# A change to a kernel

A Trainium2 kernel in raw Bass. Each change is traced through the code before it is run; then its result is given, and at the end why.

## The inputs

From the reference program:

~~~python
kernel_name = 'mk_gnn_ffn_d1_gnn_r32_56d0f5'
~~~

The reference program's inputs, by name, type and shape:

~~~text
x: float32 [3125, 256]
src: int32 [53125]
dst: int32 [53125]
L0_gnn_W1a: float32 [256, 512]
L0_gnn_b1a: float32 [512]
L0_gnn_W1b: float32 [512, 512]
L0_gnn_b1b: float32 [512]
L0_gnn_W2a: float32 [512, 512]
L0_gnn_b2a: float32 [512]
L0_gnn_W2b: float32 [512, 256]
L0_gnn_b2b: float32 [256]
L0_gnn_eps1: float32 []
L0_gnn_eps2: float32 []
L0_ffn_Wg: float32 [256, 8]
L0_ffn_bg: float32 [8]
L0_ffn_W1: float32 [8, 256, 512]
L0_ffn_b1: float32 [8, 512]
L0_ffn_W2: float32 [8, 512, 256]
L0_ffn_b2: float32 [8, 256]
~~~

## The kernel

This version passes the check below. Parts that the changes do not touch are left out, as marked.

~~~python
from contextlib import ExitStack
import concourse.bass as bass
from concourse import mybir
F32 = mybir.dt.float32
F32R = mybir.dt.float32r
F16 = mybir.dt.float16
I32 = mybir.dt.int32
U8 = mybir.dt.uint8
ALU = mybir.AluOpType
ACT = mybir.ActivationFunctionType
AX_X = mybir.AxisListType.X
ds = bass.ds
P = 128
LN_EPS = 1e-5
DT = 16
NB = 8
IG = 7
SG = 5
BW = 4
UB = 3
def gnn_moe_kernel(nc, x, src, dst, W1a, b1a, W1b, b1b, W2a, b2a, W2b, b2b, eps1, eps2,
                   Wg, bg, W1, b1, W2, b2, out):
    N, D = x.shape
    H = W1a.shape[1]
    E = Wg.shape[1]
    EDGES = src.shape[0]
    TILES = -(-N // P)
    FULL = N // P
    TAIL = N - FULL * P
    NP = TILES * P
    KD, KH = D // P, H // P
    CHUNKS = -(-EDGES // P)
    CFULL = EDGES // P
    CTAIL = EDGES - CFULL * P
    CB = -(-CHUNKS // P)
    CLAST = CHUNKS - (CB - 1) * P
    ATILES = NP // DT
    ITEMS = CHUNKS + ATILES - 1
    IGROUPS = -(-ITEMS // (2 * IG)) * 2
    IPAD = IGROUPS * IG
    MC = TILES * DT
    SW = 2 * P
    STRIPS = -(-NP // SW)
    SLAST = NP - (STRIPS - 1) * SW
    BLKS = -(-TILES // BW)
    QG = TILES // SG
    DIRECT = 13
    BLOCKS = -(-(2 * N + E * (P - 1)) // (P * UB)) * UB
    RB = TILES + 1
    BTURNS = BLOCKS // UB
    BTURNS_MIN = -(-2 * N // (P * UB))
    RW = D + 1
    assert H == 512 and D == 256 and E == 8 and TAIL > 0 and CTAIL > 0 and CFULL == CHUNKS - 1
    assert TILES == QG * SG and BLKS * BW - TILES == BW - 1 and SLAST == P and MC <= 512
    assert CB == 4 and CLAST == 32 and ITEMS < IPAD and IGROUPS % 2 == 0 and IPAD <= 1024
    assert ATILES % 8 == 0 and NB * 512 == 4096 and IG + 1 == 8 and (SW // DT) % 2 == 0
    with ExitStack() as ctx:
        def sb(name, shape, dt=F32):
            return ctx.enter_context(nc.sbuf_tensor(name, shape, dt))
        def at(off, name, shape, dt=F32):
            off = -(-off // 32) * 32
            with ExitStack() as s_:
                if off:
                    s_.enter_context(nc.sbuf_tensor(f"{name}_below", [P, off], U8))
                return s_.enter_context(nc.sbuf_tensor(name, shape, dt))
        def S(name):
            return ctx.enter_context(nc.semaphore(name))
        a_d = nc.dram_tensor("a_d", [STRIPS, P, TILES, SW], F32).ap()
        g_d = nc.dram_tensor("g_d", [TILES, P, 2 * H], F32).ap()
        rows_d = nc.dram_tensor("rows_d", [(E * RB + 1) * P, RW], F32).ap()
# ... lines 71 to 81 left out
        before = sb("before", [P, P])
        expert_id = sb("expert_id", [P, BW, E])
        row_of = sb("row_of", [P, 1])
        region = sb("region", [P, E])
        block_row = sb("block_row", [P, BLOCKS])
        fill = sb("fill", [P, RW])
        stats = sb("stats", [P, TILES, 6])
        mv = sb("mv", [P, TILES, 2])
        ln = sb("ln", [P, 6, TILES])
        per_expert = sb("per_expert", [P, 5, E])
        blocks_i = sb("blocks_i", [P, E], I32)
        ends_i = sb("ends_i", [P, E], I32)
        turns = sb("turns", [P, 2])
        turns_i = sb("turns_i", [P, 1], I32)
        real = sb("real", [P, 1])
        block_expert = sb("block_expert", [P, BLOCKS])
        block_pos = sb("block_pos", [P, 2, BLOCKS])
        block_pos_i = sb("block_pos_i", [P, BLOCKS], I32)
        block_expert_i = sb("block_expert_i", [P, BLOCKS], I32)
        dest = sb("dest", [P, BLOCKS])
        dest_i = sb("dest_i", [P, UB], I32)
        XPO = DIRECT * 2 * H * 4
        RING = XPO + TILES * 2 * D * 4
        Z3 = RING + 3 * 2 * SG * SW * 4
        X2 = Z3 + 38912
        assert TILES * 2 * H * 4 <= RING
        o = 0
        pick_m = at(o, "pick_m", [P, 2, IG, MC], F16)
        o += 2 * IG * MC * 2
        pick_s = at(o, "pick_s", [P, 2, IG, P], F16)
        o += 2 * IG * P * 2
        edge_k, edge_h, edge_l = (at(o + k * CB * P * 2, f"edge_{c}", [P, CB, P], F16) for k, c in enumerate("khl"))
        o += 3 * CB * P * 2
        from_c = at(o, "from_c", [P, CB, IPAD], F16)
# ... lines 116 to 121 left out
        o += IPAD * 2 + 16
        col_h = at(o, "col_h", [P, MC], F16)
        o += MC * 2
        ones_h = at(o, "ones_h", [P, 2], F16)
# ... lines 126 to 128 left out
        o += IPAD * 4
        key_part, key, src_low = (at(o + k * IPAD * 4, n, [P, IPAD]) for k, n in enumerate(("key_part", "key", "src_low")))
        o += 3 * IPAD * 4
        assert IPAD * 4 % 32 == 0 and o <= XPO
        o = X2 - 18432
        edge_s, edge_d, e1, e2, e3 = (at(o + k * CB * P * 4, n, [P, CB, P], I32)
                                      for k, n in enumerate(("edge_s", "edge_d", "e1", "e2", "e3")))
        o += 5 * CB * P * 4
        next_d = at(o, "next_d", [P, CB], I32)
        chunk_id = at(o + 32, "chunk_id", [P, CB])
        span_c = at(o + 64, "span_c", [P, 3, CB])
# ... lines 140 to 179 left out
        slot = at(o, "slot", [P, 2, TILES])
        slot_i = at(o + 224, "slot_i", [P, 2, TILES], I32)
        o += 448
        block_cmp = at(o, "block_cmp", [P, 2, BLOCKS, E])
        o += 2 * BLOCKS * E * 4
        assert o <= X2 - 4608
        we1 = at(0, "we1", [P, E, KD, H])
# ... lines 187 to 190 left out
        o += UB * RW * 4
        yb = at(o, "yb", [P, UB, D])
        o += UB * D * 4
        xbT = at(o, "xbT", [P, KD, P])
        o += KD * P * 4
        w_now = [at(o + u * KD * H * 4, f"w_now{u}", [P, KD, H]) for u in range(UB)]
        o += UB * KD * H * 4
        hbT = [at(o + u * KH * P * 4, f"hbT{u}", [P, KH, P]) for u in range(UB)]
        o += UB * KH * P * 4
        assert o <= RING
        psum = ctx.enter_context(nc.psum_tensor("psum", [P, 8 * 512], F32))
        bank = [psum[:, i * 512:(i + 1) * 512] for i in range(8)]
        NWEIGHTS = 13
        edges_in, pad_made, x_in, weights_in, consts = (
            S("edges_in"), S("pad_made"), S("x_in"), S("weights_in"), S("consts"))
        spans_made, cols_made, cols_read, counted, tables_made = (
            S("spans_made"), S("cols_made"), S("cols_read"), S("counted"), S("tables_made"))
        onehots, items_done, bank_free, evac = S("onehots"), S("items_done"), S("bank_free"), S("evac")
        strip_put = [S(f"strip_put{s}") for s in range(STRIPS)]
        stats_made, var_made, root_made, rstd_made, xn_made, xn_hi, xp_made = (
            S("stats_made"), S("var_made"), S("root_made"), S("rstd_made"), S("xn_made"), S("xn_hi"), S("xp_made"))
        ring_in = [S(f"ring_in{s}") for s in range(3)]
        ring_used, diag_made = S("ring_used"), S("diag_made")
        aT_out, up, up_out, mid, mid_out, down, g_hi, g_lo = (
            S("aT_out"), S("up"), S("up_out"), S("mid"), S("mid_out"), S("down"), S("g_hi"), S("g_lo"))
        g_put = [S(f"g_put{j}") for j in range(2)]
        gp_in = [S(f"gp_in{q}") for q in range(QG)]
        xs_clear, xs_in, xs_biased = S("xs_clear"), S("xs_in"), S("xs_biased")
        a2T_out, w2b_done, x2_made, x2_var, x2_root, xn2_made, xn2_turned, xn2_out, gate_sum, gate_out = (
            S("a2T_out"), S("w2b_done"), S("x2_made"), S("x2_var"), S("x2_root"), S("xn2_made"), S("xn2_turned"),
# ... lines 221 to 225 left out
        block_in = [S(f"block_in{u}") for u in range(UB)]
        bx_turned, bx_out, w_copied, bh, bg_out, by, by_out, dest_made = (
            S("bx_turned"), S("bx_out"), S("w_copied"), S("bh"), S("bg_out"), S("by"), S("by_out"), S("dest_made"))
        block_put = [S(f"block_put{u}") for u in range(UB)]
        out_put = S("out_put")
        dve, act_s, pool_s = S("dve"), S("act_s"), S("pool_s")
        CP = [P] * (CB - 1) + [CLAST]
        def tiles_of(b):
            return range(b * BW, min(b * BW + BW, TILES))
        def width(b):
            return len(tiles_of(b)) * P
        def group_of(L, b, q):
            return (L * BLKS + b) * QG + q
        def after(L, b):
            return (L, b + 1) if b + 1 < BLKS else (L + 1, 0)
        def diag_of(b, q):
            return [t for t in tiles_of(b) if t // SG == q]
# ... lines 243 to 248 left out
        def strips_of(b):
            return range(2 * b, min(2 * b + 2, STRIPS))
        def staged_slot(t):
            return t - DIRECT if DIRECT <= t < FULL else None
        def middle_turns(engine):
            engine.wait_ge(blocks_made, 1)
            return engine.value_load(turns_i[0:1, 0:1], min_val=BTURNS_MIN - 2, max_val=BTURNS - 2)
        block = ctx.enter_context(nc.Block())
        @block.sync
        def _(sp):
# ... lines 259 to 267 left out
            sp.dma_start(xp_f[0:TAIL, FULL, 1, :], x[FULL * P:N, :]).then_inc(x_in, 16)
            with nc.allow_non_contiguous_dma(reason="biases as columns, one scalar for all partitions"):
                loads = [
                    (scale[:, 0:1], eps1.rearrange("(a b) -> a b", a=1).to_broadcast([P, 1])),
# ... lines 272 to 275 left out
                    (w2b[:, :, :], W2b.rearrange("(k p) n -> p k n", p=P)),
                    (wg[:, :, :], Wg.rearrange("(k p) n -> p k n", p=P)),
                    (b1a_c[:, :], b1a.rearrange("(k p) -> p k", p=P)),
                    (b2a_c[:, :], b2a.rearrange("(k p) -> p k", p=P)),
                    (b1_c[:, :, :], b1.rearrange("e (k p) -> p e k", p=P)),
                    (b1b_c[:, :], b1b.rearrange("(k p) -> p k", p=P)),
                    (b2b_all[:, :], b2b.rearrange("(a n) -> a n", a=1).to_broadcast([P, D])),
                    (bg_all[:, :], bg.rearrange("(a n) -> a n", a=1).to_broadcast([P, E])),
                ]
                assert len(loads) == NWEIGHTS
                for to, of in loads:
                    sp.dma_start(to, of).then_inc(weights_in, 16)
            sp.wait_ge(consts, 17)
            sp.dma_start(rows_d[E * RB * P:(E * RB + 1) * P, :], fill[:, :]).then_inc(fill_put, 16)
            def load_group(L, b, q):
                g = group_of(L, b, q)
                if g >= 3:
                    sp.wait_ge(ring_used, g - 2)
                if q == 0:
                    for s in strips_of(b):
                        sp.wait_ge(strip_put[s], 16)
                if width(b) == BW * P:
                    sp.dma_start(ring[:, g % 3, :, :, :].bitcast(F32),
                                 a_d[2 * b:2 * b + 2, :, q * SG:q * SG + SG, :].rearrange("u p s d -> p u s d")).then_inc(ring_in[g % 3], 16)
                else:
                    sp.dma_start(ring[:, g % 3, 0, :, 0:P].bitcast(F32), a_d[2 * b, :, q * SG:q * SG + SG, 0:P]).then_inc(ring_in[g % 3], 16)
            for s in range(STRIPS):
                sp.wait_ge(evac, min((s + 1) * (SW // DT), ATILES) // 2)
                w = SW if s < STRIPS - 1 else SLAST
                sp.dma_start(a_d[s, :, :, 0:w], strip[:, s % 2, :, 0:w].bitcast(F32)).then_inc(strip_put[s], 16)
            for s in range(STRIPS - 2, STRIPS):
                sp.wait_ge(strip_put[s], 16)
            def put_residual(b):
                sp.wait_ge(x2_made, b + 1)
                t0, n = b * BW, len(tiles_of(b))
                if n == BW:
                    sp.dma_start(out[t0 * P:(t0 + n) * P, :].rearrange("(t p) d -> p t d", p=P), xs[:, t0:t0 + n, :]).then_inc(out_put, 16)
                else:
                    sp.dma_start(out[t0 * P:N, :], xs[0:TAIL, t0, :]).then_inc(out_put, 16)
            for L in range(2):
                for b in range(BLKS):
                    for q in range(QG):
                        load_group(L, b, q)
                        if L == 1 and 1 <= b < BLKS - 1 and q == QG - 1:
                            put_residual(b - 1)
                        if (L, b, q) == (1, 0, 2):
# ... lines 322 to 341 left out
            def load_block(m, c):
                u = c % UB
                pos = sp.value_load(block_pos_i[0:1, ds(m * UB + c, 1)], min_val=0, max_val=E * RB)
                if c >= UB:
                    sp.wait_ge(bx_turned, m * UB + (c + 1 - UB))
                    sp.wait_ge(dest_made, m * UB + (c + 1 - UB))
                sp.dma_start(xb[:, u, :], rows_d.rearrange("(b p) r -> b p r", p=P)[ds(pos, 1), :, :]
                             .rearrange("b p r -> (b p) r")).then_inc(block_in[u], 16)
            sp.wait_ge(ends_made, 1)
            for e in range(E):
                end = sp.value_load(ends_i[0:1, e:e + 1], min_val=e * RB * P, max_val=e * RB * P + N)
                sp.dma_start(rows_d[ds(end, P), :], fill[:, :]).then_inc(fill_put, 16)
            middle = middle_turns(sp)
            for k in range(2):
                sp.wait_ge(scattered[k], 16 * 2 * sum(len(tiles_of(b)) for b in range(k, BLKS, 2)))
            sp.wait_ge(fill_put, 16 * (E + 1))
            for u in range(UB):
                load_block(0, u)
            with sp.Fori(0, middle + 1) as m:
                for u in range(UB):
                    load_block(m, UB + u)
        @block.gpsimd
        def _(pool):
            f32 = dict(allow_small_or_imprecise_dtypes=True)
            pool.memset(edge_s[0:CLAST, CB - 1, :], 0).then_inc(pad_made, 1)
            pool.memset(edge_d[0:CLAST, CB - 1, :], -1).then_inc(pad_made, 1)
            pool.memset(next_d[:, :], NP - 1).then_inc(pad_made, 1)
            pool.memset(xp_f[:, FULL, 1, :], 0.0).then_inc(pad_made, 1)
            pool.iota(chunk_id[:, :], [[P, CB]], base=0, channel_multiplier=1, **f32).then_inc(consts, 1)
            pool.iota(item_h[:, :], [[1, IPAD]], base=0, channel_multiplier=0, **f32).then_inc(consts, 1)
            pool.memset(ones_h[:, :], 1.0).then_inc(consts, 1)
            pool.memset(zero[:, :], 0.0).then_inc(consts, 1)
            pool.iota(item_neg[:, :], [[-512, IPAD]], base=0, channel_multiplier=0, **f32).then_inc(consts, 1)
            pool.iota(item_row[0:1, :], [[1, IPAD]], base=1, channel_multiplier=0, **f32).then_inc(consts, 1)
            pool.iota(col_h[:, :], [[1, MC]], base=0, channel_multiplier=0, **f32).then_inc(consts, 1)
            pool.memset(ones[:, :], 1.0).then_inc(consts, 1)
            pool.memset(ident[:, :], 0.0).then_inc(consts, 1)
            pool.iota(expert_id[:, :, :], [[0, BW], [1, E]], base=0, channel_multiplier=0, **f32).then_inc(consts, 1)
            pool.iota(block_row[:, :], [[P, BLOCKS]], base=0, channel_multiplier=0, **f32).then_inc(consts, 1)
            pool.iota(row_of[:, :], [[1, 1]], base=0, channel_multiplier=1, **f32).then_inc(consts, 1)
            pool.iota(region[:, :], [[RB * P, E]], base=0, channel_multiplier=0, **f32).then_inc(consts, 1)
            pool.memset(fill[:, 0:D], 0.0).then_inc(consts, 1)
            pool.iota(fill[:, D:D + 1], [[1, 1]], base=NP, channel_multiplier=1, **f32).then_inc(consts, 1)
            pool.wait_ge(consts, 15)
            pool.affine_select(out=ident[:, :], in_=ident[:, :], compare_op=ALU.not_equal, fill=1.0,
                               base=0, pattern=[[-1, P]], channel_multiplier=1).then_inc(consts, 1)
            pool.affine_select(out=before[:, :], in_=ones[:, :], compare_op=ALU.is_gt, fill=0.0,
                               base=0, pattern=[[1, P]], channel_multiplier=-1).then_inc(consts, 1)
            def split_x(t):
                pool.wait_ge(xn_hi, t + 1)
                pool.tensor_tensor(xp[:, t, 1, :], xp_f[:, t, 1, :], xp[:, t, 0, :].bitcast(F32), ALU.subtract).then_inc(xp_made, 1)
            for t in range(TILES):
                split_x(t)
            for t in range(DIRECT, FULL):
                j = staged_slot(t) % 2
                pool.wait_ge(g_lo, t + 1)
                pool.dma_start(g_d[t, :, :], g_st[:, j, :, :].rearrange("p k n -> p (k n)").bitcast(F32)).then_inc(g_put[j], 16)
            pool.wait_ge(down, TILES)
            pool.memset(xs[:, FULL, :], 0.0).then_inc(xs_clear, 1)
            pool.wait_ge(xs_in, 32)
            pool.tensor_tensor(xs[:, :, :], xs[:, :, :],
                               b2b_all[:, :].rearrange("p (t d) -> p t d", t=1).to_broadcast([P, TILES, D]),
                               ALU.add).then_inc(xs_biased, 1)
            for b in range(BLKS):
                k, n = b % 2, len(tiles_of(b))
                if b >= 2:
                    pool.wait_ge(scattered[k], 16 * 2 * BW * (b // 2))
                else:
                    pool.wait_ge(ring_used, group_of(1, 0, 0))
                pool.iota(rows[:, k, 0:n, D:D + 1], [[P, n], [0, 1]], base=b * BW * P, channel_multiplier=1, **f32).then_inc(rows_id, 1)
                pool.wait_ge(rows_id, b + 1)
                pool.wait_ge(slots_made, b + 1)
                for j, t in enumerate(tiles_of(b)):
                    r = P if t < FULL else TAIL
                    for c in range(2):
                        pool.indirect_dma_start(rows_d[:, :], bass.IndirectOffsetOnAxis(slot_i[0:r, c, t:t + 1], 0),
                                                rows[0:r, k, j, :], None).then_inc(scattered[k], 16)
            middle = middle_turns(pool)
            pool.wait_ge(out_put, 16 * BLKS)
            with pool.Fori(0, middle + 2) as n:
                for u in range(UB):
                    pool.wait_ge(by_out, n * UB + (u + 1))
                    pool.nop(nofuse=True)
                    pool.indirect_dma_start(out[:, :], bass.IndirectOffsetOnAxis(dest_i[:, u:u + 1], 0), yb[:, u, :], None,
                                            bounds_check=N - 1, oob_is_err=False,
                                            compute_op=ALU.add).then_inc(block_put[u], 16)
                    pool.wait_ge(block_put[u], n * 16 + 16)
        @block.scalar
        def _(act):
            C3 = (CB - 1) * P
            act.wait_ge(pad_made, 3)
            with nc.allow_non_contiguous_dma(reason="the first target of every chunk"):
                act.dma_start(next_d[:, 0:CB - 1], dst[P:P + C3 * P].rearrange("(b p e) -> p b e", p=P, e=P)[:, :, 0:1]
                              .rearrange("p b e -> p (b e)")).then_inc(edges_in, 16)
                act.dma_start(next_d[0:CLAST - 2, CB - 1:CB], dst[P + C3 * P:CFULL * P].rearrange("(p e) -> p e", e=P)[:, 0:1]).then_inc(edges_in, 16)
                act.dma_start(next_d[CLAST - 2:CLAST - 1, CB - 1:CB],
                              dst[CFULL * P:CFULL * P + 1].rearrange("(p e) -> p e", p=1)).then_inc(edges_in, 16)
            act.wait_ge(cols_made, 3)
            act.copy(src_low[:, :], psum[:, 2048:2048 + IPAD]).then_inc(cols_read, 1)
            act.wait_ge(var_made, 1)
            act.activation(ln[:, 1, :], ln[:, 0, :], ACT.Sqrt).then_inc(root_made, 1)
            end_of = [act.alloc_register(f"end_of{k}") for k in range(4)]
            end = act.alloc_register("end")
            def pair(p):
                return psum[:, (p % 4) * 1024:(p % 4) * 1024 + 1024].rearrange("p (t c) -> p t c", t=2)[:, :, 0:MC]
            def clear(p):
                act.copy(pair(p), zero[:, :].rearrange("p (a b) -> p a b", a=1).to_broadcast([P, 2, MC])).then_inc(bank_free, 1)
            def norm(t):
                act.activation(xp_f[:, t, 1, :], xp_f[:, t, 1, :], ACT.Identity,
                               bias=ln[:, 5, t:t + 1], scale=ln[:, 4, t:t + 1]).then_inc(xn_made, 1)
            def round_x(t):
                act.wait_ge(xn_made, t + 1)
                act.copy(xp[:, t, 0, :], xp_f[:, t, 1, :]).then_inc(xn_hi, 1)
            act.wait_ge(tables_made, 2)
            act.wait_ge(cols_read, 2)
            for p in range(NB // 2):
                clear(p)
            act.wait_ge(rstd_made, 1)
            for p in range(ATILES // 2):
                if p % 4 == 0:
                    act.load(end_of, ends[0:1, p:p + 4])
                s, c = 2 * p // (SW // DT), 2 * p % (SW // DT)
                if c == 0 and s >= 2:
                    act.wait_ge(strip_put[s - 2], 16)
                act.reg_alu(end, end_of[p % 4], 1, ALU.max)
                act.wait_ge(items_done, act.snap(end, min_val=1, max_val=IPAD))
                act.copy(strip[:, s % 2, :, c * DT:(c + 2) * DT].rearrange("p s (t d) -> p t s d", t=2),
                         pair(p).rearrange("p t (s d) -> p t s d", d=DT)).then_inc(evac, 1)
                if p + NB // 2 < ATILES // 2:
                    act.wait_ge(evac, p + 1)
                    clear(p)
                if p % 4 == 0 and p // 4 < TILES:
# ... lines 474 to 476 left out
            def take_sums(b):
                act.wait_ge(ring_used, group_of(0, b, QG))
                for f in range(KD):
                    act.copy(aT[:, f, 0:width(b)], bank[(b % 2) * KD + f][:, 0:width(b)]).then_inc(aT_out, 1)
            def relus(b, sem, to, bias, done):
                for m in range(KH):
                    act.wait_ge(sem, b * KH + m + 1)
                    act.activation(to[:, m, 0:width(b)], bank[4 + m][:, 0:width(b)], ACT.Relu, bias=bias[:, m:m + 1]).then_inc(done, 1)
            def round_g(b):
                for j, t in enumerate(tiles_of(b)):
                    act.wait_ge(down, t + 1)
                    n = staged_slot(t)
                    if n is None:
                        act.copy(gp[:, t, 0, :], bank[4 + j]).then_inc(g_hi, 1)
                    else:
                        if n >= 2:
                            act.wait_ge(g_put[n % 2], 16 * (n // 2))
                        act.copy(g_st[:, n % 2, 0, :], bank[4 + j]).then_inc(g_hi, 1)
# ... lines 495 to 500 left out
            def residual(b):
                act.wait_ge(ring_used, group_of(1, b, QG))
                if b:
                    act.wait_ge(w2b_done, b * BW)
                for f in range(KH):
                    act.activation(a2T[:, f, 0:width(b)], bank[(b % 2) * 4 + f][:, 0:width(b)], ACT.Relu,
                                   bias=b2a_c[:, f:f + 1]).then_inc(a2T_out, 1)
            def root(b):
                act.wait_ge(x2_var, b + 1)
                act.activation(ln[:, 1, b * BW:b * BW + len(tiles_of(b))], ln[:, 0, b * BW:b * BW + len(tiles_of(b))],
                               ACT.Sqrt).then_inc(x2_root, 1)
            def take_turned(b):
                n = len(tiles_of(b))
                act.wait_ge(xn2_turned, b + 1)
                for h in range(0, n, 2):
                    k = min(2, n - h)
                    act.copy(gT[:, h:h + k, :, :].rearrange("p j k n -> p (j k n)"),
                             bank[(b % 2) * 4 + 2 + h // 2][:, 0:k * D]).then_inc(xn2_out, 1)
# ... lines 519 to 522 left out
            def take_x(m, c):
                act.wait_ge(bx_turned, m * UB + (c + 1))
                act.copy(xbT[:, :, :], bank[3][:, 0:KD * P].rearrange("p (k n) -> p k n", k=KD)).then_inc(bx_out, 1)
            def gelu(m, c):
                u = c % UB
                e = act.value_load(block_expert_i[0:1, ds(m * UB + c, 1)], min_val=0, max_val=E - 1)
                act.wait_ge(bh, m * UB + (c + 1))
                if c >= UB:
                    act.wait_ge(by, m * UB + (c + 1 - UB))
                act.nop(nofuse=True)
                for k in range(KH):
                    act.activation(hbT[u][:, k, :], bank[u][:, k * P:k * P + P], ACT.Gelu,
                                   bias=b1_c[:, ds(e, 1), k:k + 1].rearrange("p e k -> p (e k)")).then_inc(bg_out, 1)
            middle = middle_turns(act)
            take_x(0, 0)
            take_x(0, 1)
            gelu(0, 0)
            for c in range(UB):
                take_x(0, c + 2)
                gelu(0, c + 1)
            with act.Fori(0, middle) as m:
                for c in range(UB, 2 * UB):
                    take_x(m, c + 2)
                    gelu(m, c + 1)
            take_x(middle, 2 * UB - 1)
            gelu(middle, 2 * UB - 2)
            gelu(middle, 2 * UB - 1)
        @block.tensor
        def _(pe):
            HALVES = ((0, 512), (512, IPAD - 512))
            pe.wait_ge(consts, 17)
            pe.wait_ge(spans_made, 1)
            for o_, n in HALVES:
                for b in range(CB):
                    mm = pe.matmul(psum[0:1, 3072 + o_:3072 + o_ + n], ones_h[0:CP[b], 0:1], from_c[0:CP[b], b, o_:o_ + n],
                                   start=(b == 0), stop=(b == CB - 1))
            for b in range(CB):
                mm = pe.matmul(psum[0:1, 3072 + IPAD:3072 + IPAD + ATILES], ones_h[0:CP[b], 0:1], begun[0:CP[b], b, :],
                               start=(b == 0), stop=(b == CB - 1))
            mm.then_inc(counted, 1)
            pe.wait_ge(spans_made, 2)
            for k, of in enumerate((edge_h, edge_k, edge_l)):
                for o_, n in HALVES:
                    for b in range(CB):
                        mm = pe.matmul(psum[:, k * 1024 + o_:k * 1024 + o_ + n], of[0:CP[b], b, :], in_c[0:CP[b], b, o_:o_ + n],
                                       start=(b == 0), stop=(b == CB - 1))
                mm.then_inc(cols_made, 1)
            reg = [pe.alloc_register(f"item{k}") for k in range(IG + 1)]
            turn = pe.alloc_register("turn")
            pe.wait_ge(tables_made, 2)
            with pe.Fori(0, IGROUPS // 2) as n:
                for h in range(2):
                    for k in range(0, IG + 1, 4):
                        pe.load(reg[k:k + 4], table[0:1, ds(n * 2 + h, 1), k:k + 4].rearrange("p g k -> p (g k)"))
                    pe.reg_alu(turn, reg[IG], 1, ALU.max)
                    pe.wait_ge(bank_free, pe.snap(turn, min_val=1, max_val=ATILES // 2))
                    pe.wait_ge(onehots, n * 2 + (h + 1))
                    for k in range(IG):
                        off = pe.snap(reg[k], min_val=0, max_val=(NB - 1) * 512)
                        pe.matmul(psum[:, ds(off, MC)], pick_s[:, h, k, :], pick_m[:, h, k, :], start=False, stop=False,
                                  skip_group_check=True).then_inc(items_done, 1)
            def sums(L, b, q):
                g, w, pieces = group_of(L, b, q), width(b), (xp, gp)[L]
                F = (KD, KH)[L]
                base = ((b % 2) * KD, (b % 2) * 4)[L]
                pe.wait_ge(ring_in[g % 3], 16 * (g // 3 + 1))
                if diag_of(b, q):
                    pe.wait_ge(diag_made, diag_upto[L, b, q])
                for s in range(q * SG, q * SG + SG):
                    mine = s in tiles_of(b)
                    for k in range(2):
                        for f in range(F):
                            last = s == TILES - 1 and k == 1
                            to, of = bank[base + f], pieces[:, s, k, f * P:f * P + P]
                            moving = (ring[:, g % 3, :, s % SG, :] if w == BW * P else ring[:, g % 3, 0, s % SG, 0:P])
                            mm = pe.matmul(to[:, 0:w], of, moving, start=(s == 0 and k == 0), stop=last and not mine)
                            if mine:
                                j = s - b * BW
                                mm = pe.matmul(to[:, j * P:j * P + P], of, diag_lo[:, (L * BLKS + b) % 2, j, :], start=False, stop=last)
                mm.then_inc(ring_used, 1)
            def up_product(b):
                pe.wait_ge(aT_out, (b + 1) * KD)
                pe.wait_ge(g_lo, b * BW)
                for m in range(KH):
                    for k in range(KD):
                        mm = pe.matmul(bank[4 + m][:, 0:width(b)], w1a[:, k, m * P:m * P + P], aT[:, k, 0:width(b)],
                                       start=(k == 0), stop=(k == KD - 1))
                    mm.then_inc(up, 1)
            def mid_product(b):
                pe.wait_ge(up_out, (b + 1) * KH)
                for m in range(KH):
                    for k in range(KH):
                        mm = pe.matmul(bank[4 + m][:, 0:width(b)], w1b[:, k, m * P:m * P + P], hT[:, k, 0:width(b)],
                                       start=(k == 0), stop=(k == KH - 1))
                    mm.then_inc(mid, 1)
            def down_product(b, js):
                pe.wait_ge(mid_out, (b + 1) * KH)
                for j in js:
                    if b * BW + j >= TILES:
                        continue
                    for k in range(KH):
                        mm = pe.matmul(bank[4 + j], h2T[:, k, j * P:j * P + P], w2a[:, k, :], start=(k == 0), stop=(k == KH - 1))
                    mm.then_inc(down, 1)
            pe.wait_ge(evac, ATILES // 2)
            pe.wait_ge(xp_made, TILES)
            pe.wait_ge(weights_in, 16 * NWEIGHTS)
# ... lines 629 to 653 left out
            def out_product(b):
                pe.wait_ge(a2T_out, (b + 1) * KH)
                for j, t in enumerate(tiles_of(b)):
                    for k in range(KH):
                        mm = pe.matmul(bank[(b % 2) * 4 + j // 2][:, (j % 2) * D:(j % 2) * D + D], a2T[:, k, j * P:j * P + P],
                                       w2b[:, k, :], start=(k == 0), stop=(k == KH - 1))
                    mm.then_inc(w2b_done, 1)
            def turn_rows(b):
                pe.wait_ge(xn2_made, b + 1)
                for j, t in enumerate(tiles_of(b)):
                    for k in range(KD):
                        mm = pe.transpose(bank[(b % 2) * 4 + 2 + j // 2][:, (j % 2) * D + k * P:(j % 2) * D + k * P + P],
                                          rows[:, b % 2, j, k * P:k * P + P], ident[:, :])
                mm.then_inc(xn2_turned, 1)
            def gate(b):
                n = len(tiles_of(b))
                pe.wait_ge(xn2_out, min((b + 1) * 2, 2 * BLKS - 1))
                for j in range(n):
                    for k in range(KD):
                        mm = pe.matmul(bank[(b % 2) * 4][:, j * E:j * E + E], gT[:, j, k, :], wg[:, k, :],
                                       start=(k == 0), stop=(k == KD - 1))
                mm.then_inc(gate_sum, 1)
            def place(b):
                pe.wait_ge(picked, b + 1)
                n = len(tiles_of(b))
                chosen = either[:, b * BW:b * BW + n, :].rearrange("p t e -> p (t e)")
                to = bank[(b % 2) * 4 + 1]
                pe.matmul(to[:, 0:n * E], before[:, :], chosen, start=True, stop=True)
                pe.matmul(to[:, BW * E:BW * E + n * E], ones[:, :], chosen, start=True, stop=True).then_inc(placed, 1)
            for b in range(BLKS - 2):
                if b >= 1:
# ... lines 685 to 707 left out
            def turn_x(m, c):
                u = c % UB
                pe.wait_ge(block_in[u], m * 16 + (c // UB + 1) * 16)
                for k in range(KD):
                    mm = pe.transpose(bank[3][:, k * P:k * P + P], xb[:, u, k * P:k * P + P], ident[:, :])
                mm.then_inc(bx_turned, 1)
            def first_product(m, c):
                u = c % UB
                pe.wait_ge(bx_out, m * UB + (c + 1))
                pe.wait_ge(w_copied, m * UB + (c + 1))
                if c >= UB:
                    pe.wait_ge(bg_out, m * (UB * KH) + (c + 1 - UB) * KH)
                for q in range(KH):
                    for k in range(KD):
                        mm = pe.matmul(bank[u][:, q * P:q * P + P], w_now[u][:, k, q * P:q * P + P], xbT[:, k, :],
                                       start=(k == 0), stop=(k == KD - 1))
                mm.then_inc(bh, 1)
            def second_product(m, c):
                u = c % UB
                e = pe.value_load(block_expert_i[0:1, ds(m * UB + c, 1)], min_val=0, max_val=E - 1)
                if c >= UB:
                    pe.wait_ge(by_out, m * UB + (c + 1 - UB))
                for k in range(KH):
                    pe.wait_ge(bg_out, m * (UB * KH) + (c * KH + k + 1))
                    mm = pe.matmul(bank[5 + u][:, 0:D], hbT[u][:, k, :], we2[:, ds(e, 1), k, :].rearrange("p e n -> p (e n)"),
                                   start=(k == 0), stop=(k == KH - 1))
                mm.then_inc(by, 1)
            def step(m, c):
                first_product(m, c + 1)
                turn_x(m, c + 2)
                second_product(m, c)
# ... lines 739 to 753 left out
        def _(v):
            made = [0]
            def then(ins):
                made[0] += 1
                ins.then_inc(dve, 1)
                v.wait_ge(dve, made[0])
            v.wait_ge(edges_in, 16 * 9)
            v.wait_ge(consts, 7)
            v.tensor_scalar(e1[:, 0:CB - 1, :], edge_d[:, 0:CB - 1, :], 4, None, ALU.arith_shift_right)
            v.tensor_scalar(e1[0:CLAST, CB - 1, :], edge_d[0:CLAST, CB - 1, :], 4, None, ALU.arith_shift_right)
# ... lines 764 to 800 left out
            then(v.tensor_scalar(table[one, :, IG:IG + 1], last_t, 1, None, ALU.arith_shift_right))
            v.tensor_scalar(table[one, :, IG:IG + 1], table[one, :, IG:IG + 1], 1, None, ALU.add).then_inc(tables_made, 1)
            then(v.tensor_tensor(row_ends[one, :], psum[one, 3072 + IPAD:3072 + IPAD + ATILES], item_row[one, 0:ATILES], ALU.add))
            odd = row_ends[one, :].rearrange("p (k t) -> p k t", t=2)[:, :, 1]
            then(v.tensor_scalar(ends[one, :], odd, -1.0, None, ALU.add))
            v.memset(ends[one, ATILES // 2 - 1:ATILES // 2], IPAD).then_inc(tables_made, 1)
            v.wait_ge(cols_made, 2)
            then(v.scalar_tensor_tensor(out=key_part[:, :], in0=psum[:, 0:IPAD], scalar=512.0, in1=item_neg[:, :],
                                        op0=ALU.mult, op1=ALU.add))
            v.tensor_tensor(key[:, :], key_part[:, :], psum[:, 1024:1024 + IPAD], ALU.add).then_inc(cols_read, 1)
            def rstd_of(lo, hi, roots, n_roots, made_sem):
                veps, root, rec, quo, rstd = (ln[:, k, lo:hi] for k in range(5))
# ... lines 813 to 816 left out
                then(v.tensor_tensor(veps, st[2], st[5], ALU.add))
                v.tensor_scalar(mean, mean, 0.5, None, ALU.mult)
                then(v.tensor_scalar(half_gap, half_gap, 0.5, None, ALU.mult))
                v.tensor_scalar(veps, veps, 1.0 / D, LN_EPS, ALU.mult, ALU.add)
                then(v.tensor_tensor(half_gap, half_gap, half_gap, ALU.mult))
                v.tensor_tensor(veps, veps, half_gap, ALU.add).then_inc(made_sem, 1)
                v.wait_ge(roots, n_roots)
                then(v.reciprocal(rec, root))
                then(v.tensor_tensor(quo, veps, rec, ALU.mult))
                then(v.tensor_tensor(quo, quo, root, ALU.add))
                then(v.tensor_scalar(quo, quo, 0.5, None, ALU.mult))
                then(v.reciprocal(rstd, quo))
            v.wait_ge(x_in, 32)
            for t in range(TILES):
                ins = v.bn_stats(stats[:, t, :], xp_f[:, t, 1, :])
            then(ins)
            rstd_of(0, TILES, root_made, 1, var_made)
            v.scalar_tensor_tensor(out=ln[:, 5, :], in0=mv[:, :, 0], scalar=-1.0, in1=ln[:, 4, :], op0=ALU.mult,
                                   op1=ALU.mult).then_inc(rstd_made, 1)
            def onehot_group(i, h):
                for k in range(IG):
                    v.tensor_scalar(pick_s[:, h, k, :], col_h[:, 0:P], src_low[:, ds(i + k, 1)], None, ALU.is_equal)
                    ins = v.tensor_scalar(pick_m[:, h, k, :], col_h[:, :], key[:, ds(i + k, 1)], None, ALU.is_equal)
                ins.then_inc(onehots, 1)
            v.wait_ge(cols_read, 2)
            for h in range(2):
                onehot_group(h * IG, h)
            with v.Fori(1, IGROUPS // 2) as n:
                for h in range(2):
                    v.wait_ge(items_done, n * (2 * IG) + (h - 1) * IG)
                    onehot_group(n * (2 * IG) + h * IG, h)
            v.wait_ge(weights_in, 16 * NWEIGHTS)
            then(v.tensor_scalar(scale[:, :], scale[:, :], 1.0, None, ALU.add))
            def diag(L, b, q):
                g = group_of(L, b, q)
                if diag_of(b, q):
                    v.wait_ge(ring_in[g % 3], 16 * (g // 3 + 1))
                for t in diag_of(b, q):
                    j = t - b * BW
                    here = ring[:, g % 3, j // 2, t % SG, (j % 2) * P:(j % 2) * P + P]
                    then(v.scalar_tensor_tensor(out=diag_f[:, :], in0=ident[:, :], scalar=scale[:, L:L + 1], in1=here.bitcast(F32),
                                                op0=ALU.mult, op1=ALU.add))
                    then(v.tensor_copy(here, diag_f[:, :]))
                    ins = v.tensor_tensor(diag_lo[:, (L * BLKS + b) % 2, j, :], diag_f[:, :], here.bitcast(F32), ALU.subtract)
                    ins.then_inc(diag_made, 1)
                    v.wait_ge(diag_made, diag_upto[L, b, q] - len(diag_of(b, q)) + diag_of(b, q).index(t) + 1)
            def rest_of_g(b):
                for j, t in enumerate(tiles_of(b)):
                    n = staged_slot(t)
                    v.wait_ge(g_hi, t + 1)
                    hi, lo = ((gp[:, t, k, :] for k in range(2)) if n is None else (g_st[:, n % 2, k, :] for k in range(2)))
                    v.tensor_tensor(lo, bank[4 + j], hi.bitcast(F32), ALU.subtract).then_inc(g_lo, 1)
            for q in range(QG):
# ... lines 870 to 884 left out
            def add_residual(b):
                if b == 0:
                    v.wait_ge(xs_biased, 1)
                for j, t in enumerate(tiles_of(b)):
                    if j % 2 == 0:
                        v.wait_ge(w2b_done, min(t + 2, TILES))
                    ins = v.tensor_tensor(xs[:, t, :], xs[:, t, :], bank[(b % 2) * 4 + j // 2][:, (j % 2) * D:(j % 2) * D + D], ALU.add)
                ins.then_inc(x2_made, 1)
                v.wait_ge(x2_made, b + 1)
# ... lines 894 to 906 left out
            def pick_block(b):
# ... lines 908 to 926 left out
                if b == BLKS - 1:
                    then(v.tensor_tensor(either[:, ts, :], first[:, ts, :], second[:, ts, :], ALU.add))
                    v.tensor_scalar(either[:, FULL, :], either[:, FULL, :], real[:, :], None, ALU.mult).then_inc(picked, 1)
                else:
                    v.tensor_tensor(either[:, ts, :], first[:, ts, :], second[:, ts, :], ALU.add).then_inc(picked, 1)
# ... lines 932 to 976 left out
            then(v.tensor_tensor(n_e, upto[:, TILES, :], region[:, :], ALU.subtract))
            then(v.tensor_scalar(blocks_i[:, :], n_e, float(P - 1), None, ALU.add))
            then(v.tensor_scalar(blocks_i[:, :], blocks_i[:, :], 7, None, ALU.arith_shift_right))
            then(v.tensor_copy(blocks_e, blocks_i[:, :]))
            then(v.tensor_tensor_scan(end_e, blocks_e, blocks_e, 0.0, ALU.add, ALU.bypass))
            v.tensor_scalar(row_e, end_e, float(P), None, ALU.mult)
            for n in range(BTURNS_MIN, BTURNS):
                then(v.scalar_tensor_tensor(out=turns[:, (n + 1) % 2:(n + 1) % 2 + 1], in0=end_e[:, E - 1:E], scalar=float(n * UB),
                                            in1=turns[:, n % 2:n % 2 + 1], op0=ALU.is_gt, op1=ALU.add))
            then(v.tensor_scalar(gap_e, blocks_e, -1.0, float(RB), ALU.mult, ALU.add))
            then(v.memset(gap_e[:, E - 1:E], float(E * RB)))
            for e in range(E):
                v.tensor_scalar(block_cmp[:, 0, :, e], block_row[:, :], row_e[:, e:e + 1], None, ALU.is_ge)
                ins = v.tensor_scalar(block_cmp[:, 1, :, e], block_row[:, :], row_e[:, e:e + 1], gap_e[:, e:e + 1],
                                      ALU.is_ge, ALU.mult)
            then(ins)
            v.tensor_reduce(block_expert[:, :], block_cmp[:, 0, :, 0:E - 1], AX_X, ALU.add)
            then(v.tensor_reduce(block_pos[:, 0, :], block_cmp[:, 1, :, :], AX_X, ALU.add))
            v.tensor_copy(block_expert_i[:, :], block_expert[:, :])
            v.tensor_copy(turns_i[:, :], turns[:, BTURNS % 2:BTURNS % 2 + 1])
            then(v.scalar_tensor_tensor(out=block_pos[:, 1, :], in0=block_row[:, :], scalar=1.0 / P, in1=block_pos[:, 0, :],
                                        op0=ALU.mult, op1=ALU.add))
            v.tensor_scalar(block_pos_i[:, :], block_pos[:, 1, :], float(E * RB), None, ALU.min).then_inc(blocks_made, 1)
            v.wait_ge(blocks_made, 1)
            def prepare(m, c):
                i, u = m * UB + c, c % UB
                v.wait_ge(block_in[u], m * 16 + (c // UB + 1) * 16)
                v.tensor_copy(dest[:, ds(i, 1)], xb[:, u, D:D + 1]).then_inc(dest_made, 1)
                e = v.value_load(block_expert_i[0:1, ds(i, 1)], min_val=0, max_val=E - 1)
                if c >= UB:
                    v.wait_ge(bh, m * UB + (c + 1 - UB))
                v.tensor_copy(w_now[u][:, :, :], we1[:, ds(e, 1), :, :].rearrange("p e k n -> p (e k) n")).then_inc(w_copied, 1)
            def take_y(m, c):
                i, u = m * UB + c, c % UB
                e = v.value_load(block_expert_i[0:1, ds(i, 1)], min_val=0, max_val=E - 1)
                v.wait_ge(dest_made, m * UB + (c + 1))
                if c >= UB:
                    v.wait_ge(block_put[u], m * 16 + (c // UB) * 16)
                v.tensor_copy(dest_i[:, u:u + 1], dest[:, ds(i, 1)])
                v.wait_ge(by, m * UB + (c + 1))
                v.tensor_tensor(yb[:, u, :], bank[5 + u][:, 0:D], b2_all[:, ds(e, 1), :].rearrange("p e d -> p (e d)"),
                                ALU.add).then_inc(by_out, 1)
            middle = middle_turns(v)
            v.wait_ge(expert1_in, 16)
            v.wait_ge(bias2_in, 16)
            for c in range(UB):
                prepare(0, c)
            for c in range(UB):
                prepare(0, c + UB)
                take_y(0, c)
            with v.Fori(0, middle) as m:
                for c in range(UB, 2 * UB):
                    prepare(m, c + UB)
                    take_y(m, c)
            for c in range(UB, 2 * UB):
                take_y(middle, c)
_INS = ['x', 'src', 'dst', 'L0_gnn_W1a', 'L0_gnn_b1a', 'L0_gnn_W1b', 'L0_gnn_b1b', 'L0_gnn_W2a', 'L0_gnn_b2a',
        'L0_gnn_W2b', 'L0_gnn_b2b', 'L0_gnn_eps1', 'L0_gnn_eps2', 'L0_ffn_Wg', 'L0_ffn_bg', 'L0_ffn_W1', 'L0_ffn_b1',
        'L0_ffn_W2', 'L0_ffn_b2']
def kernel(**inputs):
# ... lines 1037 to 1042 left out
    for name in _INS:
        a = _np.ascontiguousarray(inputs[name]).reshape(_np.shape(inputs[name]) or (1,))
        arrays[f"in_{name}_dram"] = a
        args.append(nc.dram_tensor(f"in_{name}_dram", a.shape, _mybir.dt.from_np(a.dtype), kind="ExternalInput").ap())
    shape = tuple(inputs["x"].shape)
    args.append(nc.dram_tensor("out_0_dram", shape, _mybir.dt.float32, kind="ExternalOutput").ap())
# ... lines 1049 to 1052 left out
~~~

## The check

Each version is built for the chip and then run in the instruction-level simulator with its race detector on. The run must end, and the outputs must be finite and agree with the reference within bounds. A version can fail by a data race, a semaphore race, a deadlock, NaN or inf, wrong values, a read of memory that it has not written, or a refusal by the build. The simulator fills memory that was never written with NaN and refuses most reads of bytes that still belong to an earlier tile.

## Change 1, to the kernel above

~~~diff
--- before.py
+++ after.py
@@ -15,6 +15,7 @@
 DT = 16
 NB = 8
 IG = 7
+POOLED = (1, 3, 5)
 SG = 5
 BW = 4
 UB = 3
@@ -100,6 +101,8 @@
         block_expert_i = sb("block_expert_i", [P, BLOCKS], I32)
         dest = sb("dest", [P, BLOCKS])
         dest_i = sb("dest_i", [P, UB], I32)
+        put_before = sb("put_before", [P, BTURNS, UB])
+        put_upto = sb("put_upto", [P, BLOCKS], I32)
         XPO = DIRECT * 2 * H * 4
         RING = XPO + TILES * 2 * D * 4
         Z3 = RING + 3 * 2 * SG * SW * 4
@@ -205,7 +208,7 @@
             S("edges_in"), S("pad_made"), S("x_in"), S("weights_in"), S("consts"))
         spans_made, cols_made, cols_read, counted, tables_made = (
             S("spans_made"), S("cols_made"), S("cols_read"), S("counted"), S("tables_made"))
-        onehots, items_done, bank_free, evac = S("onehots"), S("items_done"), S("bank_free"), S("evac")
+        onehots, onehots_p, items_done, bank_free, evac = S("onehots"), S("onehots_p"), S("items_done"), S("bank_free"), S("evac")
         strip_put = [S(f"strip_put{s}") for s in range(STRIPS)]
         stats_made, var_made, root_made, rstd_made, xn_made, xn_hi, xp_made = (
             S("stats_made"), S("var_made"), S("root_made"), S("rstd_made"), S("xn_made"), S("xn_hi"), S("xp_made"))
@@ -285,7 +288,7 @@
                 assert len(loads) == NWEIGHTS
                 for to, of in loads:
                     sp.dma_start(to, of).then_inc(weights_in, 16)
-            sp.wait_ge(consts, 17)
+            sp.wait_ge(consts, 19)
             sp.dma_start(rows_d[E * RB * P:(E * RB + 1) * P, :], fill[:, :]).then_inc(fill_put, 16)
             def load_group(L, b, q):
                 g = group_of(L, b, q)
@@ -382,7 +385,9 @@
             pool.iota(region[:, :], [[RB * P, E]], base=0, channel_multiplier=0, **f32).then_inc(consts, 1)
             pool.memset(fill[:, 0:D], 0.0).then_inc(consts, 1)
             pool.iota(fill[:, D:D + 1], [[1, 1]], base=NP, channel_multiplier=1, **f32).then_inc(consts, 1)
-            pool.wait_ge(consts, 15)
+            pool.iota(put_before[:, :, 0:1], [[16, BTURNS], [0, 1]], base=-16, channel_multiplier=0, **f32).then_inc(consts, 1)
+            pool.iota(put_before[:, :, 1:UB], [[16, BTURNS], [0, UB - 1]], base=0, channel_multiplier=0, **f32).then_inc(consts, 1)
+            pool.wait_ge(consts, 17)
             pool.affine_select(out=ident[:, :], in_=ident[:, :], compare_op=ALU.not_equal, fill=1.0,
                                base=0, pattern=[[-1, P]], channel_multiplier=1).then_inc(consts, 1)
             pool.affine_select(out=before[:, :], in_=ones[:, :], compare_op=ALU.is_gt, fill=0.0,
@@ -390,7 +395,20 @@
             def split_x(t):
                 pool.wait_ge(xn_hi, t + 1)
                 pool.tensor_tensor(xp[:, t, 1, :], xp_f[:, t, 1, :], xp[:, t, 0, :].bitcast(F32), ALU.subtract).then_inc(xp_made, 1)
-            for t in range(TILES):
+            def onehot_group(i, h):
+                for k in POOLED:
+                    ins = pool.tensor_scalar(pick_s[:, h, k, :], col_h[:, 0:P], src_low[:, i + k:i + k + 1], None, ALU.is_equal)
+                ins.then_inc(onehots_p, 1)
+            pool.wait_ge(cols_read, 2)
+            t = 0
+            for g in range(IGROUPS):
+                if g >= 2:
+                    pool.wait_ge(items_done, (g - 1) * IG)
+                onehot_group(g * IG, g % 2)
+                while t < TILES and CHUNKS + 2 * (4 * t + 2) + 2 <= (g + 1) * IG:
+                    split_x(t)
+                    t += 1
+            for t in range(t, TILES):
                 split_x(t)
             for t in range(DIRECT, FULL):
                 j = staged_slot(t) % 2
@@ -418,14 +436,29 @@
                                                 rows[0:r, k, j, :], None).then_inc(scattered[k], 16)
             middle = middle_turns(pool)
             pool.wait_ge(out_put, 16 * BLKS)
-            with pool.Fori(0, middle + 2) as n:
+            def add_rows(u):
+                pool.nop(nofuse=True)
+                pool.indirect_dma_start(out[:, :], bass.IndirectOffsetOnAxis(dest_i[:, u:u + 1], 0), yb[:, u, :], None,
+                                        bounds_check=N - 1, oob_is_err=False,
+                                        compute_op=ALU.add).then_inc(block_put[u], 16)
+            def other_expert(i, u):
+                landed = pool.value_load(put_upto[0:1, ds(i, 1)], min_val=1, max_val=16 * BTURNS)
+                pool.wait_ge(block_put[(u - 1) % UB], landed)
+            for u in range(UB):
+                pool.wait_ge(by_out, u + 1)
+                if u == 2:
+                    pool.wait_ge(block_put[0], 16)
+                if u:
+                    other_expert(u, u)
+                add_rows(u)
+            with pool.Fori(1, middle + 2) as n:
                 for u in range(UB):
                     pool.wait_ge(by_out, n * UB + (u + 1))
-                    pool.nop(nofuse=True)
-                    pool.indirect_dma_start(out[:, :], bass.IndirectOffsetOnAxis(dest_i[:, u:u + 1], 0), yb[:, u, :], None,
-                                            bounds_check=N - 1, oob_is_err=False,
-                                            compute_op=ALU.add).then_inc(block_put[u], 16)
-                    pool.wait_ge(block_put[u], n * 16 + 16)
+                    pool.wait_ge(block_put[(u - 2) % UB], n * 16 + (16 if u == 2 else 0))
+                    other_expert(n * UB + u, u)
+                    add_rows(u)
+            for u in range(UB):
+                pool.wait_ge(block_put[u], middle * 16 + 32)
         @block.scalar
         def _(act):
             C3 = (CB - 1) * P
@@ -550,7 +583,7 @@
         @block.tensor
         def _(pe):
             HALVES = ((0, 512), (512, IPAD - 512))
-            pe.wait_ge(consts, 17)
+            pe.wait_ge(consts, 19)
             pe.wait_ge(spans_made, 1)
             for o_, n in HALVES:
                 for b in range(CB):
@@ -577,6 +610,7 @@
                     pe.reg_alu(turn, reg[IG], 1, ALU.max)
                     pe.wait_ge(bank_free, pe.snap(turn, min_val=1, max_val=ATILES // 2))
                     pe.wait_ge(onehots, n * 2 + (h + 1))
+                    pe.wait_ge(onehots_p, n * 2 + (h + 1))
                     for k in range(IG):
                         off = pe.snap(reg[k], min_val=0, max_val=(NB - 1) * 512)
                         pe.matmul(psum[:, ds(off, MC)], pick_s[:, h, k, :], pick_m[:, h, k, :], start=False, stop=False,
@@ -835,7 +869,8 @@
                                    op1=ALU.mult).then_inc(rstd_made, 1)
             def onehot_group(i, h):
                 for k in range(IG):
-                    v.tensor_scalar(pick_s[:, h, k, :], col_h[:, 0:P], src_low[:, ds(i + k, 1)], None, ALU.is_equal)
+                    if k not in POOLED:
+                        v.tensor_scalar(pick_s[:, h, k, :], col_h[:, 0:P], src_low[:, ds(i + k, 1)], None, ALU.is_equal)
                     ins = v.tensor_scalar(pick_m[:, h, k, :], col_h[:, :], key[:, ds(i + k, 1)], None, ALU.is_equal)
                 ins.then_inc(onehots, 1)
             v.wait_ge(cols_read, 2)
@@ -993,6 +1028,10 @@
             v.tensor_reduce(block_expert[:, :], block_cmp[:, 0, :, 0:E - 1], AX_X, ALU.add)
             then(v.tensor_reduce(block_pos[:, 0, :], block_cmp[:, 1, :, :], AX_X, ALU.add))
             v.tensor_copy(block_expert_i[:, :], block_expert[:, :])
+            then(v.tensor_tensor(block_cmp[:, 0, 1:BLOCKS, 0], block_expert[:, 1:BLOCKS], block_expert[:, 0:BLOCKS - 1], ALU.not_equal))
+            then(v.scalar_tensor_tensor(out=block_cmp[:, 0, 1:BLOCKS, 1], in0=block_cmp[:, 0, 1:BLOCKS, 0], scalar=16.0,
+                                        in1=put_before[:, :, :].rearrange("p n u -> p (n u)")[:, 1:BLOCKS], op0=ALU.mult, op1=ALU.add))
+            v.tensor_scalar(put_upto[:, 1:BLOCKS], block_cmp[:, 0, 1:BLOCKS, 1], 1.0, None, ALU.max)
             v.tensor_copy(turns_i[:, :], turns[:, BTURNS % 2:BTURNS % 2 + 1])
             then(v.scalar_tensor_tensor(out=block_pos[:, 1, :], in0=block_row[:, :], scalar=1.0 / P, in1=block_pos[:, 0, :],
                                         op0=ALU.mult, op1=ALU.add))
~~~

### Trace

1. Hunks in order.
- `POOLED = (1, 3, 5)`: a set of one-hot indices.
- New SBUF `put_before` [P, BTURNS, UB] F32 and `put_upto` [P, BLOCKS] I32.
- New semaphore `onehots_p`.
- `consts` waits on sp and pe go 17 to 19. Pool gains two iotas and its own wait goes 15 to 17.
- Pool writes `pick_s` for k = 1, 3, 5, interleaved with `split_x`.
- The final accumulating DMAs into `out` are no longer fully serial; waits on `block_put[]` are partly loaded from `put_upto`.
- pe also waits `onehots_p`; the vector engine skips k in POOLED for `pick_s`.
- The vector engine makes `put_upto` through `block_cmp`.

2. Sizes. CB=4 and CLAST=32 give CHUNKS = 416. TILES is a multiple of 5 and is 1 mod 4; TILES = 25 fits `MC <= 512` (MC=400), so ATILES = 200, ITEMS = 615, IGROUPS = 88, IPAD = 616, which agrees with `ITEMS < IPAD`. BLOCKS is about 57, so the two new tensors add about 0.5 KiB per partition. Hidden allocations prevent a full total.

3. `consts`. Increments before the old wait: chunk_id, item_h, ones_h, zero, item_neg, item_row, col_h, ones, ident, expert_id, block_row, row_of, region, two for fill = 15. Two new iotas make 17, two `affine_select` make 19. The vector wait of 7 still ends at col_h, since the new iotas come last. The counts close.

4. Are `put_before` bytes ready for the vector read? The vector engine waits `items_done` in its one-hot loop; those come from pe, which waited `consts` 19. Ordered. Contents: u=0 gives 16n-16, u=1,2 give 16n; both slices together cover all elements.

5. One-hots on Pool. Operands are SBUF: `col_h` F16, a [P,1] F32 column of `src_low`, output F16; no PSUM is touched, which the Trainium skill's PSUM page forbids for GpSimd. `src_low` is written by act with `cols_read`; the other increment is the vector `key`, and Pool waits for 2. `col_h` is Pool's own and `consts` 17 was waited. The k sets {1,3,5} and {0,2,4,6} are disjoint and cover 0..6.

6. Reuse of the halves. Group g writes half g%2 after `items_done` >= (g-1)*7. g=2 waits 7, which is all of group 0; g=87 waits 602, groups 0..85. pe waits `onehots_p` >= n*2+h+1, that is g+1, and the single increment is on the last of Pool's three writes. The GPSIMD page says Pool cores may run apart between instructions; does the increment on the last write cover the first two? Each core handles its own 16 partitions in order, and completion joins all cores, so the increment of the third instruction covers the earlier ones. Closed.

7. Can interleaving `split_x` deadlock? `split_x(t)` waits `xn_hi` t+1, from `round_x(t)` on act inside the evacuation loop; its exact turn is in left-out lines. Act at pair p, the last pair apart, waits `ends[p]`, built as begun + (2p+2) - 1, at most CHUNKS + 2p+1. Pool calls `split_x(t)` only once CHUNKS + 2(4t+2) + 2 <= (g+1)*7. For p = 4t+2 the need is at most 416+8t+5, below 416+8t+6. t=0: bound 422, g=60 (427). t=12: bound 518, g=73 (518). t=24: bound 614, g=87 (616), while pair 98 needs at most 613. So Pool has already delivered every group act needs up to p=4t+2. The visible `if p % 4 == 0 and p // 4 < TILES` fits normalisation at 4t; the rounding turn is unseen, and the constant in the condition covers 4t+2. Pool is not needed elsewhere meanwhile: `xp_made` is waited by pe only after `evac` is complete. No printed line forms a cycle.

8. Startup cycle? Pool waits `cols_read` 2, which needs `cols_made`, which needs pe past `consts` 19; Pool has posted those before. Closed.

9. `put_upto` computation. `block_cmp[:, 0, 1:BLOCKS, 0]` overwrites bytes read by the `block_expert` reduce; the next reduce is wrapped in `then`, whose wait follows both, so the reads are over and `block_expert` is readable. not_equal gives 0/1; the next instruction computes 16*ne + put_before, behind `then`; the last clamps to at least 1 and converts. Its inputs are behind `then`. `put_upto` is followed on the same engine by a `then` and by the `blocks_made` increment, and Pool waits `blocks_made` in `middle_turns`. Column 0 is never written: is it read? Loads start at i=1 (`if u:`), and the loop starts at n*UB=3. Closed.

10. Values. i=1 (n=0,u=1): same expert 0 becomes 1, different 16, on `block_put[0]`. i=3 (n=1,u=0): 0 to 1 or 16 on `block_put[2]`, whose turn 0 total is 16. n=5,u=2: 80 or 96 on `block_put[1]`, whose total after block 16 is 96. Last turn: at most 16*BTURNS, the declared maximum. Every wanted value is reached by DMAs already issued, so no hang. The value 1 is a partial count under the DMA page's account of 16 separate increments, but it guards no data: only one DMA feeds the semaphore then.

11. Which accumulates overlap? Block i waits for i-2: u=0 waits `block_put[1]` >= 16n, u=1 waits `block_put[2]` >= 16n, u=2 waits `block_put[0]` >= 16n+16. All are block i-2. In the prologue u=2 waits `block_put[0]` 16. Block i-3 was waited by block i-1. So only i-1 may be in flight, and only for the same expert. The DMA page warns that an accumulate beside another access of the same bytes loses one. Do same-expert blocks share rows of `out`? One expert holds a token once if first and second choices differ (the pick is left out, unchanged), and fill rows carry ids >= NP, above `bounds_check=N - 1`. Turns past the real blocks have expert E-1 and only fill rows. The bytes are disjoint. A detector working on whole-tensor extents would object, but the two unordered scatters per tile into `rows_d[:, :]` would meet it too; that is indirect evidence, not for an accumulate.

12. Semaphore ambiguity on `block_put[u]`: the DMA of turn n on it is issued after that of turn n-1 has landed (block i-3 waited by i-1), so two never share it in flight.

13. `yb` and `dest_i` reuse. `take_y` waits `block_put[u]` >= 16*(m + c//UB) before writing dest_i[:, u] and yb[:, u]. For turn 1 it is 16, turn 0's DMA. It remains exact with overlapped DMAs, since other u use other columns.

14. Loop bounds: prologue turn 0, then n = 1..middle+1; middle >= BTURNS_MIN-2 > 0. End waits are 16*(middle+2), matching middle+2 turns. `by_out` values match the old n*UB+u+1. The register wait form already occurs on act with `items_done`.

15. Weighing. No fault was found. The riskiest new access is the pair of overlapping accumulates into `out`, closed by `other_expert(n * UB + u, u)` together with the i-2 wait. Remaining doubts are the detector's view of that pair, the unseen rounding turn, and SBUF room. The forecast is a pass.

Verdict before the run: it passes the check (chance of passing: 80 in 100).

### Result

The version failed with a semaphore race.

~~~text
SemaphoreRace: Pool (I-1204) waits for semaphore $191 block_put0 >= 1, which can be met part-way through Pool (I-1192) (incremented it to 16): on hardware the wait may pass before all of it has landed.
~~~

## Trying a fix

Pool waits for `block_put0 >= 1` while the only DMA feeding it, the `add_rows(0)` of the prologue, adds 16. The DMA's engines count separately, so 1 is a partial completion. Step 10 met this value and cleared it because it guards no data, but the wait's passing is still undefined against that DMA. The value comes from `ALU.max` with 1.0: `put_before` is 0 for i = 1, 2 and 3, and with an unchanged expert the sum is 0, clamped to 1. Every other sum is already a positive multiple of 16. A repair has to make the three exceptions whole completions. A floor of 16 does this for all three semaphores; each awaited DMA is already issued, and later same-expert pairs still overlap.

~~~diff
--- before.py
+++ after.py
@@ -443,5 +443,5 @@
                                         compute_op=ALU.add).then_inc(block_put[u], 16)
             def other_expert(i, u):
-                landed = pool.value_load(put_upto[0:1, ds(i, 1)], min_val=1, max_val=16 * BTURNS)
+                landed = pool.value_load(put_upto[0:1, ds(i, 1)], min_val=16, max_val=16 * BTURNS)
                 pool.wait_ge(block_put[(u - 1) % UB], landed)
             for u in range(UB):
@@ -1032,5 +1032,5 @@
             then(v.scalar_tensor_tensor(out=block_cmp[:, 0, 1:BLOCKS, 1], in0=block_cmp[:, 0, 1:BLOCKS, 0], scalar=16.0,
                                         in1=put_before[:, :, :].rearrange("p n u -> p (n u)")[:, 1:BLOCKS], op0=ALU.mult, op1=ALU.add))
-            v.tensor_scalar(put_upto[:, 1:BLOCKS], block_cmp[:, 0, 1:BLOCKS, 1], 1.0, None, ALU.max)
+            v.tensor_scalar(put_upto[:, 1:BLOCKS], block_cmp[:, 0, 1:BLOCKS, 1], 16.0, None, ALU.max)
             v.tensor_copy(turns_i[:, :], turns[:, BTURNS % 2:BTURNS % 2 + 1])
             then(v.scalar_tensor_tensor(out=block_pos[:, 1, :], in0=block_row[:, :], scalar=1.0 / P, in1=block_pos[:, 0, :],
~~~

Every loaded count becomes a positive multiple of 16, reached by DMAs already issued, so no partial wait or deadlock follows. From block 4 on, an uncounted DMA on the same semaphore was issued after the counted ones had landed, so that wait is well defined. No space or count changes. The remaining risk is that the first race hid an objection to two same-expert accumulates into `out` in flight together; their real rows are disjoint. Chance of passing: 82 in 100.

The patched version passed the check.

The pass confirms that whole counts clear the race and that no objection to the overlapping accumulates was hidden; the patched version was not run on a chip. The floor adds more order than the data needs: blocks 1 to 3 lose their same-expert overlap with the block before. A repair did not have to make the three exceptions whole completions: leaving out the wait where the expert is unchanged would also remove the partial count, though that was not tried. "real rows are disjoint" guesses at left-out picking lines.

## Why change 1 failed

The deciding rule is the check's: a wait must not be satisfiable part-way through a DMA's increment. The Trainium skill's DMA page gives the ground: only the full 16 means that all data has landed. Before the change, `pool.wait_ge(block_put[u], n * 16 + 16)` after each accumulate asked for a full count.

On a chip the early pass would likely harm nothing (not run). With one expert the two accumulates are meant to overlap, and reuse of `yb` and `dest_i` has its own full waits. When the expert changes, the value is already a full count. So the repair gives the checker a sound wait that this data did not need. This rests on one expert's blocks naming distinct rows of `out`, whose picking lines are not printed.

The trace in hindsight. Step 10 went wrong. It named the value "a partial count under the DMA page's account of 16 separate increments", and closed it because "it guards no data: only one DMA feeds the semaphore then". That may serve as an argument about data on the chip, but the check lists a semaphore race as its own failure and does not ask what the wait protects. A single DMA is enough for it, since its own increments can meet the wait at different moments. The printed `1.0, None, ALU.max` and `.then_inc(block_put[u], 16)` put the two numbers side by side, and the waits on `block_put` with written-out counts all use multiples of 16.

Step 12 asked only whether two DMAs share the semaphore in flight. Its order holds, and it keeps the patched version's later waits sound, but it missed ambiguity within one DMA. Step 15 then left the partial count out of its remaining doubts. Step 10 also skipped i=2, which meets the same floor on `block_put[1]`. The counts in steps 3 and 14 hold.

To carry over. When a wait value on a DMA semaphore is computed or clamped at run time, evaluate it for every trip, the first ones included, and require a multiple of the full increment of 16. A value between 0 and 16 fails this check, where the waiting engine does not yet know that the DMA has landed, even where one DMA alone feeds the semaphore and no data depends on the wait.
